# A change to a kernel

A Trainium2 kernel in raw Bass. Each change is traced through the code before it is run; then its result is given, and at the end why.

## The inputs

From the reference program:

~~~python
kernel_name = 'mk_vit_tower_cls_d1_tok_img1024_r4_2eb281'
~~~

The reference program's inputs, by name, type and shape:

~~~text
x: float32 [16, 3, 256, 256]
cls_tok: float32 [1, 1, 256]
L0_attn_in_proj_w: float32 [768, 256]
L0_attn_in_proj_b: float32 [768]
L0_attn_out_w: float32 [256, 256]
L0_attn_out_b: float32 [256]
L0_ffn_w1: float32 [1024, 256]
L0_ffn_conv_w: float32 [1024, 1, 3]
L0_ffn_conv_b: float32 [1024]
L0_ffn_w2: float32 [256, 1024]
~~~

## The kernel

This version passes the check below. Parts that the changes do not touch are left out, as marked.

~~~python
from contextlib import ExitStack
import concourse.bass as bass
from concourse import mybir
ALU = mybir.AluOpType
ACT = mybir.ActivationFunctionType
AX = mybir.AxisListType.X
F32 = mybir.dt.float32
F16 = mybir.dt.float16
BF16 = mybir.dt.bfloat16
I32 = mybir.dt.int32
P = 128
B, CH, H, W = 16, 3, 256, 256
D = 256
S = H + 1
TOPK = 27
TILE_SLOTS = ((0, 1, 2, 3), (4, 5, 6, 7), (), (8, 9), (10, 11), (12, 13), (14,), (15,), ())
GB = 4
GROUPS = B // GB
BLK = P // GB
ROWS = H // BLK
ROW9 = ROWS + 1
PAIRS = ROWS // 2
PADW = W + 2
SLOTS = 32
HEADS, HD = 16, 16
HEADS_HALF = HEADS // 2
FF = 1024
FT = FF // P
DT = D // P
# ... lines 30 to 35 left out
C_IDENT, C_IOTA, C_MEAN, C_MEANC, C_ONES = 0, 128, 256, 384, 512
# ... lines 37 to 59 left out
class Chain:
    def __init__(self, eng, sem, base=0, lag=0):
        self.eng, self.sem, self.base, self.lag, self.n = eng, sem, base, lag, 0
    def __call__(self, ins):
        self.n += 1
        ins.then_inc(self.sem, 1)
        if self.n > self.lag:
            self.eng.wait_ge(self.sem, self.base + self.n - self.lag)
    def all(self):
        self.eng.wait_ge(self.sem, self.base + self.n)
    def row(self, f):
        if f == 1:
# ... lines 72 to 78 stand in the diff
    IMG_IN = 16 * 3 * GB * CH
    OUT_DONE = 16 * (GB + 1)
    with ExitStack() as ctx:
        def sb(name, shape, dt=F32):
            return ctx.enter_context(nc.sbuf_tensor(name, shape, dt))
        def sem(name):
            return ctx.enter_context(nc.semaphore(name))
        banks = [ctx.enter_context(nc.psum_tensor(f"bank{i}", [P, 512], F32)) for i in range(8)]
        cst = sb("cst", [P, C_WIDTH])
        ident = cst[:, C_IDENT:C_IDENT + P]
# ... lines 89 to 95 left out
        h9 = sb("h9", [P, ROW9, D])
        ycls = sb("ycls", [P, 1, D])
        out9 = sb("out9", [P, ROW9, D])
        win = sb("win", [P, DT, 3 * D])
# ... lines 100 to 103 left out
        bv_row = sb("bv_row", [P, D])
# ... lines 105 to 108 left out
        e9 = sb("e9", [P, ROW9])
        small = sb("small", [P, 16, ROW9])
# ... lines 111 to 115 left out
        xT = sb("xT", [P, DT, GB, S])
# ... lines 117 to 121 left out
        def arena(name, words):
            mem, used = sb(name, [P, words]), [0]
            def take(n):
                used[0] += n
                assert used[0] <= words, (name, used)
                return mem[:, used[0] - n:used[0]]
# ... lines 128 to 130 left out
        take, again = arena("arena1", 18 * CH * W)
# ... lines 132 to 135 left out
        ln = [take(ROW9 * D).rearrange("p (r w) -> p r w", w=D) for _ in range(4)]
        diag = take(ROW9 * P).rearrange("p (r n) -> p r n", r=ROW9)
        take, again = arena("arena2", FT * ROW9 * P)
        stage, stage2 = take(FT * D), take(FT * D)
        again()
        y8 = take(ROWS * D).rearrange("p (r w) -> p r w", w=D)
# ... lines 142 to 156 stand in the diff
        def fq_tile(t):
            room = f4[:, t - 1, :, :, :].rearrange("p j b r -> p (j b r)") if t else xT.rearrange("p t b n -> p (t b n)")
            return room[:, 0:ROW9 * P // 2].bitcast(BF16)
        gpad = sb("gpad", [P, 4, S + 2])
        ydw = xT.rearrange("p t b n -> p (t b) n")
        clsT = sb("clsT", [P, DT])
        vcls = sb("vcls", [1, D])
# ... lines 164 to 169 left out
        def y_row(j):
            return y8[:, j, :] if j < ROWS else ycls[:, 0, :]
# ... lines 172 to 176 left out
        const_in = sem("const_in")
# ... lines 178 to 187 left out
        vnorm = sem("vnorm"); vtiles = sem("vtiles"); vquant = sem("vquant")
        h_saved = sem("h_saved")
        vcls_psum = sem("vcls_psum"); sum2 = sem("sum2"); mean2 = sem("mean2")
# ... lines 191 to 198 left out
        rstep = sem("rstep"); rstepsq = sem("rstepsq")
        root_in = sem("root_in"); root_seed = sem("root_seed")
# ... lines 201 to 206 stand in the diff
        onehot_ready = sem("onehot_ready")
        yT_psum = sem("yT_psum"); yT_taken = sem("yT_taken")
        clsT_psum = sem("clsT_psum"); clsT_taken = sem("clsT_taken")
        qtok_psum = sem("qtok_psum"); qtok_taken = sem("qtok_taken")
        mean_psum = sem("mean_psum")
        q_psum = sem("q_psum"); q_taken = sem("q_taken")
        ohT_psum = sem("ohT_psum"); ohT_taken = sem("ohT_taken")
        k_psum = sem("k_psum"); k_taken = sem("k_taken")
        v_psum = sem("v_psum"); v_taken = sem("v_taken")
        qbd_ready = sem("qbd_ready")
        score_psum = sem("score_psum"); score_max = sem("score_max")
        exps = sem("exps"); attn_ready = sem("attn_ready")
        attnT_psum = sem("attnT_psum"); attnT_taken = sem("attnT_taken")
# ... lines 220 to 223 left out
        diag_ready = sem("diag_ready"); row_psum = sem("row_psum"); row_taken = sem("row_taken")
# ... lines 225 to 229 left out
        fq_ready = sem("fq_ready"); o_psum = sem("o_psum"); o_taken = sem("o_taken")
        out_ready = sem("out_ready"); out_done = sem("out_done")
        A0, A1, B0, B1, C0, C1, T0, T1 = banks
# ... lines 233 to 238 left out
        def _(sp):
            def load_images(g):
                for b in range(GB):
                    lo = b * BLK
                    for c in range(CH):
                        body = x[bass.ds((g * GB + b) * CH + c, 1), :, :].rearrange("o (p r) w -> (o p) r w", r=ROWS)
                        sp.dma_start(img[lo:lo + BLK, c, 1:ROWS + 1, 1:W + 1], body).then_inc(img_in, 16)
# ... lines 246 to 250 left out
            sp.dma_start(h9[:, ROWS, :], cls_tok[0:1, :].to_broadcast([P, D])).then_inc(const_in, 16)
# ... lines 252 to 257 left out
            sp.dma_start(win[:, :, :], w_in.rearrange("(t p) n -> p t n", p=P)).then_inc(const_in, 16)
            sp.dma_start(wout[:, :, :], w_out.rearrange("(t p) n -> p t n", p=P)).then_inc(const_in, 16)
            sp.dma_start(bin_col[:, :], b_qk).then_inc(const_in, 16)
            sp.dma_start(bv_row[:, :], b_v[0:1, :].to_broadcast([P, D])).then_inc(const_in, 16)
            sp.dma_start(bo_row[:, :], b_out[0:1, :].to_broadcast([P, D])).then_inc(const_in, 16)
            sp.dma_start(cw[:, :, :], conv_w).then_inc(const_in, 16)
            sp.dma_start(cb[:, :], conv_b).then_inc(const_in, 16)
            def group(g, first=False, last=False):
# ... lines 266 to 268 left out
                if first:
                    sp.wait_ge(e_ready, 1)
                    sp.dma_start(ec_dram, e9[0:1, ROWS:ROW9]).then_inc(e_out, 16)
# ... lines 272 to 274 left out
                sp.dma_start(e_dram, e9[:, 0:ROWS]).then_inc(e_out, 16)
                sp.wait_ge(e_out, g * 16 + 32)
                sp.dma_start(topk[:, 0, 1:S], e_dram.rearrange("(b r) j -> b (r j)", b=GB)).then_inc(erow_in, 16)
# ... lines 278 to 280 left out
                sp.dma_start(s_dram.rearrange("(b r) j -> b (r j)", b=GB), topk[:, 4, 1:S]).then_inc(slots_out, 16)
# ... lines 282 to 286 left out
                sp.dma_start(slot9[:, ROWS:ROW9], c_dram).then_inc(slot9_in, 16)
# ... lines 288 to 307 left out
        def _(dve):
# ... lines 309 to 313 left out
            def bc(a, n):
                return a.unsqueeze(2).to_broadcast([a.shape[0], a.shape[1], n])
            def hi(out_, in_):
                return v.tensor_scalar(out_.bitcast(I32), in_.bitcast(I32), HI_MASK, None, ALU.bitwise_and)
            def tt(o, a, b, op):
                return v.tensor_tensor(o, a, b, op)
# ... lines 320 to 334 left out
            def exact_root(step, val, o, n_root):
                rows = val.shape[1]
                r, hr, sh, sl, t = (small[:, k, 0:rows] for k in range(8, 13))
                dve.wait_ge(root_seed, n_root)
# ... lines 339 to 345 left out
                step(tt(r, r, t, ALU.subtract))
                step(tt(t, sl, sl, ALU.mult))
                step(tt(r, r, t, ALU.subtract))
                step(tt(r, r, hr, ALU.mult))
                step(tt(o, o, r, ALU.add))
            def rows_of(lo, hi_):
                return [a[:, 0:hi_ - lo, :] for a in ln]
            def norm_mean(step, lo, hi_):
# ... lines 354 to 382 stand in the diff
                rows_stt(d, qh, sdl, d, ALU.add)
                rows_stt(d, ql, sdh, d, ALU.add)
# ... lines 385 to 392 stand in the diff
                v.tensor_scalar(e9[:, lo:hi_], e9[:, lo:hi_], 1.0, None, ALU.mult).then_inc(e_ready, 1)
            def px(row, w):
# ... lines 395 to 397 left out
            def magnitude_rows(g, i, slot):
# ... lines 399 to 409 left out
                for f in F:
                    gy = tmp[f][1]
                    u.row(f)
                    tt(gy, gy, px(2 * i + f + 2, 2), ALU.subtract).then_inc(gy_ready, 1)
# ... lines 414 to 470 left out
                for f in F:
                    a, b, mx, mn, mh, ml, t = tmp[f]
                    u.row(f)
                    stt(b, b, -QGRID, t, ALU.add, ALU.subtract).then_inc(ratio, 1)
                slot(3)
                for f in F:
                    a, b, mx, uu = tmp[f][0:4]
                    dve.wait_ge(rgrid, n2 + f + 1)
                    stt(a, uu, -RGRID, b, ALU.add, ALU.subtract).then_inc(resid, 1)
# ... lines 480 to 508 left out
                for f in F:
                    s1, xp = tmp[f][5:7]
                    u.row(f)
                    tt(xp, s1, sh16[:, f], ALU.subtract).then_inc(rstep, 1)
# ... lines 513 to 572 left out
            def ffn_quantize(step, gf, meanwhile_1, meanwhile_2):
                am, sc, dq = small2[:, 0, :], small2[:, 1, :], small2[:, 2, :]
                for b in range(GB):
                    dve.wait_ge(f_ready, gf * GB + b + 1)
                    ins = v.tensor_reduce(fmax[:, :, b, :], f4[:, :, :, b, :].rearrange("p t j r -> p j r t"), AX, ALU.max,
                                          apply_absolute_value=True)
                ins.then_inc(fmax_ready, 1)
                meanwhile_1()
                for k in range(3):
                    dve.wait_ge(fmaxT_psum, gf * 3 + k + 1)
                    bank = (T0, T1, C0)[k]
                    nr = (4, 4, 1)[k]
                    v.tensor_reduce(am[:, 4 * k:4 * k + nr], bank[:, 0:nr * P].rearrange("p (r n) -> p r n", n=P),
                                    AX, ALU.max).then_inc(fmaxT_taken, 1)
                dve.wait_ge(fmaxT_taken, gf * 3 + 3)
                step(v.tensor_scalar(am, am, 1e-5, None, ALU.max))
                step(v.reciprocal(sc, am))
                step(v.tensor_scalar(sc, sc, 127.0, None, ALU.mult))
                step(v.tensor_scalar(dq, am, alpha[:, 1:2], None, ALU.mult))
                tt(onehot[:, :, :], ident.unsqueeze(1).to_broadcast([P, ROW9, P]), bc(sc, P), ALU.mult).then_inc(diag2_ready, 1)
                meanwhile_2()
                dve.wait_ge(row2_taken, gf * 3 + 3)
                u = Chain(dve, vquant, gf * QUANT_STEPS, lag=1)
                f3 = f4.rearrange("p t j b r -> p t (j b r)")
                for t in range(FT + 1):
                    if t < FT:
                        u(tt(f3[:, t, :], f3[:, t, :], s2B.rearrange("p j b r -> p (j b r)"), ALU.mult))
                    else:
                        u.all()
                    if t > 0:
                        u(v.tensor_scalar(fq_tile(t - 1), f3[:, t - 1, :], ROUND, ROUND, ALU.add, ALU.subtract))
                assert u.n == QUANT_STEPS, u.n
                u.all()
                v.memset(small[:, 13, 0:1], 0.0).then_inc(fq_ready, 1)
            def ffn_result(step, gf):
                dq = small2[:, 2, :]
                for k in range(5):
# ... lines 610 to 614 left out
                    ins.then_inc(o_taken, 1)
                dve.wait_ge(o_taken, gf * 5 + 5)
                v.memset(small[:, 15, 0:1], 0.0).then_inc(out_ready, 1)
# ... lines 618 to 620 left out
            def select(step, g):
# ... lines 622 to 624 left out
                src = er
                for k in range(4):
                    settle()
                    step(v.max(best[:, k, :], src))
                    if k < 3:
                        settle()
                        step(v.match_replace(ew, best[:, k, :], src, -1.0))
                        src = ew
# ... lines 633 to 641 left out
                step(stt(slot, cum, -float(SLOTS), tk, ALU.add, ALU.mult))
                step(v.tensor_scalar(slot, slot, col(K_ROWBASE, GB), None, ALU.add))
                v.tensor_copy(clsslot[:, :], slot[:, 0:1].to_broadcast([GB, BLK])).then_inc(slots_ready, 1)
            def slots_to_onehots(step, g):
                dve.wait_ge(slot9_in, g * 32 + 32)
                step(tt(onehot[:, :, :], iota.unsqueeze(1).to_broadcast([P, ROW9, P]), bc(slot9[:, :], P), ALU.is_equal))
# ... lines 648 to 659 stand in the diff
                             bc(mask_h, SLOTS), ALU.mult)
                ins.then_inc(qbd_ready, 1)
            def score_maxima(step, g, b):
                nb = g * GB + b
                for hg in range(4):
                    dve.wait_ge(score_psum, nb * 4 + hg + 1)
                    ins = v.tensor_reduce(sm[:, 0, hg:hg + 1], (C0, C1, T0, T1)[hg][:, 0:S], AX, ALU.max, negate=True)
                step(ins)
                v.tensor_scalar(sm[:, 1, :], sm[:, 0, :], 0.25, None, ALU.mult).then_inc(score_max, 1)
            def attention_weights(step, g, b):
                nb = g * GB + b
                dve.wait_ge(exps, nb * 4 + 4)
                step(v.reciprocal(sm[:, 3, :], sm[:, 2, :]))
                for hg in range(4):
                    v.tensor_scalar(attn[:, hg, :], attn[:, hg, :], sm[:, 3, hg:hg + 1], None, ALU.mult).then_inc(attn_ready, 1)
            def context(step, g, b):
# ... lines 676 to 682 stand in the diff
                    v.tensor_reduce(ctxT[:, t, b * SLOTS:(b + 1) * SLOTS],
                                    ctxm[:, t, :, :].rearrange("p h q -> p q h"), AX, ALU.add).then_inc(ctxT_ready, 1)
            def attend(step, g):
                dve.wait_ge(osel_psum, g + 1)
                step(stt(osel, A0[:, 0:D], col(K_KEEP), bo_row[:, :], ALU.mult, ALU.add))
                dve.wait_ge(mean_psum, g + 1)
                stt(osel, A1[:, 0:D], 1.0 / S, osel, ALU.mult, ALU.add).then_inc(osel_ready, 1)
# ... lines 690 to 710 left out
                for r_ in range(ROW9):
                    ins = v.tensor_scalar(z[:, r_, :], z[:, r_, :], sc[:, r_:r_ + 1], ROUND, ALU.mult, ALU.add)
                step(ins)
# ... lines 714 to 720 stand in the diff
            def first_rows(step, g):
                dve.wait_ge(img_in, g * IMG_IN + IMG_IN)
                for f in range(2):
                    step(edge_row(edge[:, f], f))
                settle()
# ... lines 726 to 756 stand in the diff
            with dve.Fori(0, PAIRS) as i:
                magnitude_rows(0, i, lambda k: None)
            step = Chain(dve, vstep0)
            dve.wait_ge(table_in, 16)
            dve.wait_ge(const_in, 16 * 8)
            step(v.tensor_copy(identb[:, :], ident))
# ... lines 763 to 767 left out
            for k, (raw, dst) in enumerate(((stage, w1q), (stage2, w2q))):
                a = alpha[:, k:k + 1]
                dve.wait_ge(wsum, k + 1)
                step(v.tensor_scalar(a, (C0, C1)[k][:, 0:1], 1.0 / (FF * D), 1e-5, ALU.mult, ALU.max))
                step(v.reciprocal(small[:, 0, 0:1], a))
                step(v.tensor_scalar(raw, raw, small[:, 0, 0:1], ROUND, ALU.mult, ALU.add))
                step(v.tensor_scalar(raw, raw, ROUND, -1.0, ALU.subtract, ALU.max))
# ... lines 775 to 787 stand in the diff
            settle()
            assert norm_step.n == NORM_STEPS + 1, norm_step.n
            with dve.Fori(1, GROUPS) as g:
                gl = g - 1
                norm_step = Chain(dve, vnorm, g * NORM_STEPS + 1)
                step = Chain(dve, vstep, gl * G_STEPS)
                first_rows(norm_step, g)
                magnitude_rows(g, 0, slots_0(step, gl))
                magnitude_rows(g, 1, slots_1(step, gl))
                context(step, gl, 3)
                attend(step, gl)
                settle()
                with dve.Fori(0, 2) as j:
# ... lines 801 to 818 stand in the diff
            attend(step, gl)
            settle()
# ... lines 821 to 826 left out
            ffn_quantize(step, gl, lambda: None, lambda: None)
            ffn_result(step, gl)
# ... lines 829 to 839 stand in the diff
                for f in F:
                    b = tmp[f][1]
                    act.wait_ge(gy_ready, n2 + f + 1)
                    s.activation(b, b, ACT.Abs)
                for f in F:
                    s.activation(edge[:, f], edge[:, 2 + f], ACT.Copy).then_inc(edge_moved, 1)
# ... lines 846 to 852 left out
                for f in F:
                    mx, t = tmp[f][2], tmp[f][6]
                    act.wait_ge(maxima, n2 + f + 1)
                    s.activation(t, mx, ACT.Square).then_inc(astep, 1)
# ... lines 857 to 861 left out
                for f in F:
                    b = tmp[f][1]
                    act.wait_ge(quot, n2 + f + 1)
                    s.activation(b, b, ACT.Copy, bias=QGRID, scale=-1.0).then_inc(qgrid, 1)
                slot(2)
                for f in F:
                    b, uu = tmp[f][1], tmp[f][3]
                    act.wait_ge(ratio, n2 + f + 1)
                    s.activation(uu, b, ACT.Copy, bias=RGRID).then_inc(rgrid, 1)
                for f in F:
                    uu, hsq = tmp[f][3:5]
                    act.wait_ge(rgrid, n2 + f + 1)
                    s.activation(hsq, uu, ACT.Square, bias=col(K_NRGRID)).then_inc(hisq, 1)
                for f in F:
                    a, lsq = tmp[f][0], tmp[f][5]
                    act.wait_ge(resid, n2 + f + 1)
                    s.activation(lsq, a, ACT.Square).then_inc(residsq, 1)
# ... lines 879 to 885 left out
                for f in F:
                    rsq = tmp[f][0]
                    act.wait_ge(root16, n2 + f + 1)
                    s.activation(rsq, sh16[:, f], ACT.Square).then_inc(root16sq, 1)
                slot(6)
                for f in F:
                    xsq, xp = tmp[f][1], tmp[f][6]
                    act.wait_ge(rstep, n2 + f + 1)
                    s.activation(xsq, xp, ACT.Square).then_inc(rstepsq, 1)
                slot(7)
                slot(8)
            def ffn_tiles(gf, j, k):
# ... lines 898 to 903 left out
                if k in (2, len(TILE_SLOTS) - 1):
                    half = 0 if k == 2 else 1
                    nb = gf * GB + 2 * j + half + 1
                    act.wait_ge(y_conv, nb)
                    fb = f4[:, :, :, bass.ds(2 * j + half, 1), :].rearrange("p t j o r -> p t j (o r)")
                    s.activation(fb[:, :, 0:ROWS, :], ydw[:, :, 1:S].rearrange("p t (r j) -> p t j r", j=ROWS), ACT.Silu)
                    s.activation(fb[:, :, ROWS, :], ydw[:, :, 0:1].to_broadcast([P, FT, BLK]), ACT.Silu).then_inc(f_ready, 1)
                    act.wait_ge(f_ready, nb)
                    s.activation(idle[:, half:half + 1], clsT[:, 0:1], ACT.Copy)
            def ffn_scales(gf):
                for k in range(3):
                    nr = (4, 4, 1)[k]
                    act.wait_ge(row2_psum, gf * 3 + k + 1)
# ... lines 917 to 923 stand in the diff
                    if i == 0:
                        for c in range(DT):
                            s.activation(xT[:, c, :, 0:1], clsT[:, c:c + 1].unsqueeze(1).to_broadcast([P, GB, 1]), ACT.Copy)
                    s.activation(xT[:, t, :, 1 + k * P:1 + (k + 1) * P].rearrange("p b (j r) -> p b j r", j=4),
                                 (T0, T1)[i % 2][:, :].rearrange("p (j b r) -> p b j r", j=4, b=GB),
                                 ACT.Copy).then_inc(yT_taken, 1)
# ... lines 930 to 936 stand in the diff
                    act.wait_ge(ohT_psum, g * 3 + k + 1)
                    s.activation(onehotT[:, 4 * k:4 * k + nr, :],
                                 (T0, T1, B1)[k][:, 0:nr * P].rearrange("p (r n) -> p r n", n=P),
                                 ACT.Copy).then_inc(ohT_taken, 1)
# ... lines 941 to 947 stand in the diff
                for hg in range(4):
                    s.activation(attn[:, hg, :], (C0, C1, T0, T1)[hg][:, 0:S], ACT.Exp, scale=0.25,
                                 bias=sm[:, 1, hg:hg + 1], accum_out=sm[:, 2, hg:hg + 1]).then_inc(exps, 1)
# ... lines 951 to 961 stand in the diff
            def attend(g):
                total, nmean, sq, rms = (token[:, k, :] for k in range(4))
                for k in range(5):
                    act.wait_ge(res_taken, g * 5 + k + 1)
                    for r_ in range(2 * k, min(2 * k + 2, ROW9)):
                        ins = s.activation(ln[1][:, r_, :], out9[:, r_, :], ACT.Copy, accum_out=total[:, r_:r_ + 1])
# ... lines 968 to 974 left out
                s.activation(rms, sq, ACT.Sqrt, scale=1.0 / D, bias=col(K_EPS)).then_inc(root2, 1)
# ... lines 976 to 988 left out
                for k in range(3):
                    act.wait_ge(row_psum, g * 3 + k + 1)
                    bank = (B0, B1, C0)[k]
                    if k < 2:
                        for j in range(4):
                            ins = s.activation(row_cols(rowB[:, :, :], 4 * k + j),
                                               bank[:, j * P:(j + 1) * P].rearrange("p (b r) -> p b r", b=GB), ACT.Copy)
                    else:
                        ins = s.activation(rowB[:, :, 0:1], bank[:, 0:P:BLK].unsqueeze(2), ACT.Copy)
# ... lines 998 to 1029 stand in the diff
                magnitude_rows(g, 0, slots_0(gl))
                magnitude_rows(g, 1, slots_1(gl))
# ... lines 1032 to 1045 stand in the diff
                for k in range(len(TILE_SLOTS)):
                    ffn_tiles(gl, j, k)
            ffn_scales(gl)
        @block.tensor
        def _(pe):
            mm = nc.tensor.matmul
            tr = nc.tensor.transpose
            pe.wait_ge(const_in, 16 * 8)
            for k in range(2):
                pe.wait_ge(wabs, k + 1)
                mm((C0, C1)[k][:, 0:1], ones, alpha[:, k:k + 1], start=True, stop=True).then_inc(wsum, 1)
            pe.wait_ge(e_ready, 1)
            for t in range(DT):
                tr((A0, A1)[t][:, 0:P], y_row(ROWS)[:, t * P:(t + 1) * P], ident).then_inc(clsT_psum, 1)
            pe.wait_ge(clsT_taken, DT)
            for k in range(DT):
                ins = mm(B0[0:1, 0:D], clsT[:, k:k + 1], win[:, k, 2 * D:3 * D], start=(k == 0), stop=(k == DT - 1))
            ins.then_inc(vcls_psum, 1)
            def feed_forward(g):
                pe.wait_ge(zT_taken, g * 3 + 3)
                pe.wait_ge(row_taken, g * 3 + 3)
                for b in range(GB):
# ... lines 1068 to 1082 left out
                for k in range(3):
                    for j in range((4, 4, 1)[k]):
                        ins = mm((B0, B1, C1)[k][:, j * P:(j + 1) * P], ones, onehot[:, 4 * k + j, :], start=True, stop=True)
# ... lines 1086 to 1088 left out
                for k in range(5):
                    for r in range(2 * k, min(2 * k + 2, ROW9)):
                        for t in range(FT):
                            ins = mm((A0, A1, C0, C1, B0)[k][:, (r % 2) * D:(r % 2 + 1) * D],
                                     fq_tile(t)[:, r * P:(r + 1) * P], w2q[:, t, :], start=(t == 0), stop=(t == FT - 1))
                    ins.then_inc(o_psum, 1)
            def transposed(g):
                pe.wait_ge(e_ready, g + 2)
                pe.wait_ge(clsT_taken, 2)
                for i in range(4):
                    t, k = i // 2, i % 2
                    if i >= 2:
                        pe.wait_ge(yT_taken, g * 4 + i - 1)
# ... lines 1102 to 1169 stand in the diff
                ins.then_inc(mean_psum, 1)
                pe.wait_ge(ctxT_ready, g * (2 * GB) + 2 * GB)
                for k in range(DT):
                    ins = mm(A0[:, 0:D], ctxT[:, k, :], wout[:, k, :], start=(k == 0), stop=(k == DT - 1))
# ... lines 1174 to 1190 left out
                for k in range(3):
                    for j in range((4, 4, 1)[k]):
                        ins = mm((B0, B1, C0)[k][:, j * P:(j + 1) * P], ones, diag[:, 4 * k + j, :], start=True, stop=True)
                    ins.then_inc(row_psum, 1)
            transposed(0)
            with pe.Fori(1, GROUPS) as g:
                attention(g - 1)
                feed_forward(g - 1)
                transposed(g)
            attention(GROUPS - 1)
            feed_forward(GROUPS - 1)
def build(nc, arrays):
    def inp(name, shape):
        return nc.dram_tensor(name, shape, F32, kind="ExternalInput").ap()
    args = [inp(n, a.shape) for n, a in arrays.items()]
    out = nc.dram_tensor("out", (B, S, D), F32, kind="ExternalOutput").ap()
# ... lines 1207 to 1234 left out
~~~

## The check

Each version is built for the chip and then run in the instruction-level simulator with its race detector on. The run must end, and the outputs must be finite and agree with the reference within bounds. A version can fail by a data race, a semaphore race, a deadlock, NaN or inf, wrong values, a read of memory that it has not written, or a refusal by the build. The simulator fills memory that was never written with NaN and refuses most reads of bytes that still belong to an earlier tile.

## Change 1, to the kernel above

~~~diff
--- before.py
+++ after.py
@@ -72,7 +72,7 @@
             self.all()
 def tower_kernel(nc, x, cls_tok, w_in, b_qk, b_v, w_out, b_out, w1, conv_w, conv_b, w2, const, out):
     U_STEPS = 60
-    NORM_STEPS = 56
+    NORM_STEPS = 52
     G_STEPS = 40
     TILE_STEPS = 30
     QUANT_STEPS = 2 * FT
@@ -142,15 +142,15 @@
         qtokT = take(DT * P).rearrange("p (t n) -> p t n", t=DT)
         qT = take(DT * P).rearrange("p (t n) -> p t n", t=DT)
         onecls = take(P)
-        kT = take(DT * S).rearrange("p (t n) -> p t n", t=DT)
-        V = take(2 * D).rearrange("p (t n) -> p t n", t=2)
+        kT = take(2 * DT * S).rearrange("p (f t n) -> p f t n", f=2, t=DT)
+        V = take(2 * 2 * D).rearrange("p (f t n) -> p f t n", f=2, t=2)
         qbd = take(DT * HEADS_HALF * SLOTS).rearrange("p (t h q) -> p t h q", t=DT, q=SLOTS)
         attn = take(4 * S).rearrange("p (g n) -> p g n", g=4)
         attnT = take(2 * 2 * 2 * P).rearrange("p (f t n) -> p f t n", f=2, t=2)
         attnT2 = take(2 * 2 * P).rearrange("p (f n) -> p f n", f=2)
         ctxm = take(DT * HEADS_HALF * SLOTS).rearrange("p (t h q) -> p t h q", t=DT, q=SLOTS)
         ctxT = take(DT * P).rearrange("p (t n) -> p t n", t=DT)
-        osel = take(D)
+        osel = qtokT.rearrange("p t n -> p (t n)")
         sm = take(4 * 4).rearrange("p (k g) -> p k g", k=4)
         again()
         f4 = take(FT * ROW9 * P).rearrange("p (t j b r) -> p t j b r", t=FT, j=ROW9, b=GB)
@@ -201,6 +201,7 @@
         wabs = sem("wabs"); wsum = sem("wsum")
         root2 = sem("root2")
         ctxT_ready = sem("ctxT_ready")
+        d_ready = sem("d_ready"); squares = sem("squares")
         y_ready = sem("y_ready"); e_ready = sem("e_ready")
         e_out = sem("e_out"); erow_in = sem("erow_in")
         slots_ready = sem("slots_ready"); slots_out = sem("slots_out"); slot9_in = sem("slot9_in")
@@ -354,29 +355,35 @@
                 rows = hi_ - lo
                 mean = small[:, 0, 0:rows]
                 ordered_sum(step, rows, h9[:, lo:hi_, :], 16, mean)
-                step(v.tensor_scalar(mean, mean, 1.0 / D, None, ALU.mult))
-            def norm_variance(step, lo, hi_):
+                step(v.tensor_scalar(mean, mean, -1.0 / D, None, ALU.mult))
+            def norm_variance(step, lo, hi_, n_root):
                 rows = hi_ - lo
                 d, q, qh, ql = rows_of(lo, hi_)
                 mean, var = small[:, 0, 0:rows], small[:, 1, 0:rows]
-                step(tt(d, h9[:, lo:hi_, :], bc(mean, D), ALU.subtract))
-                step(tt(q, d, d, ALU.mult))
+                for j in range(rows):
+                    v.tensor_scalar(d[:, j, :], h9[:, lo + j, :], mean[:, j:j + 1], None, ALU.add).then_inc(d_ready, 1)
+                dve.wait_ge(squares, n_root)
                 ordered_sum(step, rows, q, 8, var)
                 v.tensor_scalar(var, var, 1.0 / D, EPS, ALU.mult, ALU.add).then_inc(root_in, 1)
             def norm_rows(step, lo, hi_, yy, n_root, before_y=None):
                 rows = hi_ - lo
                 d, q, qh, ql = rows_of(lo, hi_)
                 mean, var, sd, rsd, sdh, sdl, ssq, nrsd = (small[:, k, 0:rows] for k in range(8))
-                def rows_stt(o, a, s, b, op1):
+                def rows_stt(o, a, s, b, op1, ready=None):
                     for j in range(rows):
                         ins = stt(o[:, j, :], a[:, j, :], s[:, j:j + 1], b[:, j, :], ALU.mult, op1)
-                    step(ins)
+                        if ready is not None:
+                            ins.then_inc(ready, 1)
+                    if ready is None:
+                        step(ins)
                 exact_root(step, var, sd, n_root)
                 step(v.reciprocal(rsd, sd))
                 step(v.tensor_scalar(nrsd, rsd, -1.0, None, ALU.mult))
                 step(hi(sdh, sd))
                 step(tt(sdl, sd, sdh, ALU.subtract))
-                step(tt(q, d, bc(rsd, D), ALU.mult))
+                for j in range(rows):
+                    ins = v.tensor_scalar(q[:, j, :], d[:, j, :], rsd[:, j:j + 1], None, ALU.mult)
+                step(ins)
                 step(hi(qh, q))
                 step(tt(ql, q, qh, ALU.subtract))
                 rows_stt(d, qh, sdh, d, ALU.subtract)
@@ -385,8 +392,8 @@
                 rows_stt(d, ql, sdl, d, ALU.add)
                 if before_y is not None:
                     before_y()
-                rows_stt(yy, d, nrsd, q, ALU.add)
-                step(tt(q, yy, yy, ALU.mult))
+                rows_stt(yy, d, nrsd, q, ALU.add, y_ready)
+                dve.wait_ge(squares, n_root + 1)
                 ordered_sum(step, rows, q, 8, ssq)
                 v.tensor_scalar(ssq, ssq, 1.0, None, ALU.mult).then_inc(root_in, 1)
                 exact_root(step, ssq, e9[:, lo:hi_], n_root + 1)
@@ -648,12 +655,16 @@
                 v.tensor_scalar(onecls, onehot[:, ROWS, :], col(K_FIRST), None, ALU.mult).then_inc(onehot_ready, 1)
             def selected_tokens(step, g):
                 dve.wait_ge(qtok_psum, g + 1)
-                v.tensor_copy(qtokT, A0[:, 0:DT * P].rearrange("p (t n) -> p t n", t=DT)).then_inc(qtok_taken, 1)
-            def values_queries(step, g, b):
+                v.tensor_copy(qtokT, C0[:, 0:DT * P].rearrange("p (t n) -> p t n", t=DT)).then_inc(qtok_taken, 1)
+            def values(step, g, b):
                 dve.wait_ge(v_psum, g * GB + b + 1)
-                tt(V, B0[:, :].rearrange("p (t n) -> p t n", t=2),
+                tt(V[:, b % 2], B0[:, :].rearrange("p (t n) -> p t n", t=2),
                    bv_row[:, :].unsqueeze(1).to_broadcast([P, 2, D]), ALU.add).then_inc(v_taken, 1)
-                dve.wait_ge(q_taken, g * 2 + 2)
+            def queries(step, g, b):
+                if b == 0:
+                    dve.wait_ge(q_taken, g * 2 + 2)
+                else:
+                    dve.wait_ge(score_psum, (g * GB + b) * 4)
                 for t in range(DT):
                     ins = tt(qbd[:, t, :, :],
                              qT[:, t, b * SLOTS:(b + 1) * SLOTS].unsqueeze(1).to_broadcast([P, HEADS_HALF, SLOTS]),
@@ -676,7 +687,7 @@
                 nb = g * GB + b
                 for t in range(DT):
                     dve.wait_ge(ctx_psum, nb * 2 + t + 1)
-                    tt(ctxm[:, t, :, :], (C0, C1)[t][:, 0:HEADS_HALF * SLOTS].rearrange("p (h q) -> p h q", q=SLOTS),
+                    tt(ctxm[:, t, :, :], (T0, T1)[t][:, 0:HEADS_HALF * SLOTS].rearrange("p (h q) -> p h q", q=SLOTS),
                        bc(mask_h, SLOTS), ALU.mult).then_inc(ctx_taken, 1)
                 for t in range(DT):
                     dve.wait_ge(ctx_taken, nb * 2 + t + 1)
@@ -714,7 +725,6 @@
                 v.tensor_scalar(zq[:, :, :], z, ROUND, None, ALU.subtract).then_inc(zq_ready, 1)
                 tt(diag[:, :, :], ident.unsqueeze(1).to_broadcast([P, ROW9, P]), bc(dq, P), ALU.mult).then_inc(diag_ready, 1)
                 dve.wait_ge(zq_ready, g + 1)
-                dve.wait_ge(row_psum, g * 3 + 3)
             def norm_tokens(step, g, before_y=None):
                 norm_rows(step, 0, ROWS, y8, g * 2 + 3, before_y)
                 dve.wait_ge(e_ready, g + 2)
@@ -726,31 +736,35 @@
             def slots_0(step, g):
                 def slot(k):
                     if k == -1: select(step, g)
-                    if k == 0: slots_to_onehots(step, g)
+                    if k == 0:
+                        slots_to_onehots(step, g)
+                        values(step, g, 0)
                     if k == 1: selected_tokens(step, g)
-                    if k == 2: values_queries(step, g, 0)
+                    if k == 2: queries(step, g, 0)
                     if k == 3: score_maxima(step, g, 0)
-                    if k == 5: attention_weights(step, g, 0)
-                    if k == 7:
+                    if k == 5: values(step, g, 1)
+                    if k == 6: attention_weights(step, g, 0)
+                    if k == 7: queries(step, g, 1)
+                    if k == 8:
                         context(step, g, 0)
-                        values_queries(step, g, 1)
-                    if k == 8:
-                        score_maxima(step, g, 1)
                         dve.wait_ge(h_saved, g + 1)
                 return slot
             def slots_1(step, g):
                 def slot(k):
-                    if k == -2: attention_weights(step, g, 1)
+                    if k == -2: score_maxima(step, g, 1)
                     if k == 0:
-                        context(step, g, 1)
-                        values_queries(step, g, 2)
-                    if k == 1: score_maxima(step, g, 2)
-                    if k == 2: attention_weights(step, g, 2)
-                    if k == 4:
-                        context(step, g, 2)
-                        values_queries(step, g, 3)
-                    if k == 6: score_maxima(step, g, 3)
-                    if k == 7: attention_weights(step, g, 3)
+                        attention_weights(step, g, 1)
+                        values(step, g, 2)
+                        queries(step, g, 2)
+                    if k == 2: context(step, g, 1)
+                    if k == 3: score_maxima(step, g, 2)
+                    if k == 5:
+                        attention_weights(step, g, 2)
+                        values(step, g, 3)
+                        queries(step, g, 3)
+                    if k == 6: context(step, g, 2)
+                    if k == 7: score_maxima(step, g, 3)
+                    if k == 8: attention_weights(step, g, 3)
                 return slot
             norm_step = Chain(dve, vnorm)
             first_rows(norm_step, 0)
@@ -775,13 +789,13 @@
                 step(v.tensor_scalar(dst.rearrange("p t n -> p (t n)"), raw, 1.0, None, ALU.min))
             step(v.tensor_scalar(alpha[:, :], alpha[:, :], 1.0 / 127.0, None, ALU.mult))
             norm_mean(step, ROWS, ROW9)
-            norm_variance(step, ROWS, ROW9)
+            norm_variance(step, ROWS, ROW9, 1)
             norm_rows(step, ROWS, ROW9, ycls[:, :, :], 1)
             v.memset(gpad[:, :, :], 0.0).then_inc(gpad_zero, 1)
             dve.wait_ge(gpad_zero, 1)
             dve.wait_ge(e_ready, 1)
             norm_mean(norm_step, 0, ROWS)
-            norm_variance(norm_step, 0, ROWS)
+            norm_variance(norm_step, 0, ROWS, 3)
             norm_tokens(norm_step, 0)
             dve.wait_ge(vcls_psum, 1)
             norm_step(tt(vcls[:, :], B0[0:1, 0:D], bv_row[0:1, :], ALU.add))
@@ -801,18 +815,22 @@
                     w = Chain(dve, vtiles, (gl * 2 + j) * TILE_STEPS, lag=1)
                     magnitude_rows(g, 2 + j, lambda k: ffn_tiles(w, gl, j, k) if k >= 0 else None)
                     assert w.n == TILE_STEPS, w.n
-                ffn_quantize(step, gl, lambda: norm_mean(norm_step, 0, ROWS), lambda: norm_variance(norm_step, 0, ROWS))
+                ffn_quantize(step, gl, lambda: norm_mean(norm_step, 0, ROWS), lambda: norm_variance(norm_step, 0, ROWS, g * 2 + 3))
                 norm_tokens(norm_step, g, lambda: dve.wait_ge(o_psum, gl * 5 + 5))
                 ffn_result(step, gl)
                 assert (norm_step.n, step.n) == (NORM_STEPS, G_STEPS), (norm_step.n, step.n)
             gl = GROUPS - 1
             step = Chain(dve, vstep, gl * G_STEPS)
+            values(step, gl, 0)
             select(step, gl)
             slots_to_onehots(step, gl)
             selected_tokens(step, gl)
+            queries(step, gl, 0)
             for b in range(GB):
-                values_queries(step, gl, b)
                 score_maxima(step, gl, b)
+                if b < GB - 1:
+                    values(step, gl, b + 1)
+                    queries(step, gl, b + 1)
                 attention_weights(step, gl, b)
                 context(step, gl, b)
             dve.wait_ge(h_saved, gl + 1)
@@ -829,11 +847,18 @@
         @block.scalar
         def _(act):
             s = nc.scalar
-            def roots_of(base, lo, hi_):
-                act.wait_ge(root_in, base)
-                s.activation(small[:, 2, 0:hi_ - lo], small[:, 1, 0:hi_ - lo], ACT.Sqrt).then_inc(root_seed, 1)
-                act.wait_ge(root_in, base + 1)
-                s.activation(e9[:, lo:hi_], small[:, 6, 0:hi_ - lo], ACT.Sqrt).then_inc(root_seed, 1)
+            def norm_squares(src, ready, base, rows):
+                for j in range(rows):
+                    act.wait_ge(ready, base + j + 1)
+                    ins = s.activation(ln[1][:, j, :], src[:, j, :], ACT.Square)
+                ins.then_inc(squares, 1)
+            def norm_roots(n_root, base, lo, hi_, yy):
+                rows = hi_ - lo
+                act.wait_ge(root_in, n_root)
+                s.activation(small[:, 2, 0:rows], small[:, 1, 0:rows], ACT.Sqrt).then_inc(root_seed, 1)
+                norm_squares(yy, y_ready, base, rows)
+                act.wait_ge(root_in, n_root + 1)
+                s.activation(e9[:, lo:hi_], small[:, 6, 0:rows], ACT.Sqrt).then_inc(root_seed, 1)
             def magnitude_rows(g, i, slot):
                 n2 = (g * PAIRS + i) * 2
                 F = range(2)
@@ -917,7 +942,7 @@
                     s.activation(s2B[:, 4 * k:4 * k + nr, :, :].rearrange("p j b r -> p (j b r)"),
                                  (B0, B1, C1)[k][:, 0:nr * P], ACT.Copy).then_inc(row2_taken, 1)
             def norm_tokens(g):
-                roots_of(g * 2 + 3, 0, ROWS)
+                norm_roots(g * 2 + 3, g * ROWS + 1, 0, ROWS, y8)
                 for i in range(4):
                     t, k = i // 2, i % 2
                     act.wait_ge(yT_psum, g * 4 + i + 1)
@@ -930,7 +955,7 @@
             def queries(g):
                 for t in range(DT):
                     act.wait_ge(q_psum, g + 1)
-                    s.activation(qT[:, t, :], B0[:, t * P:(t + 1) * P], ACT.Identity,
+                    s.activation(qT[:, t, :], C1[:, t * P:(t + 1) * P], ACT.Identity,
                                  bias=bin_col[:, t:t + 1]).then_inc(q_taken, 1)
                 for k in range(3):
                     nr = (4, 4, 1)[k]
@@ -941,7 +966,7 @@
             def keys(g, b):
                 for t in range(DT):
                     act.wait_ge(k_psum, (g * GB + b) * 2 + t + 1)
-                    s.activation(kT[:, t, :], (A0, A1)[t][:, 0:S], ACT.Identity,
+                    s.activation(kT[:, b % 2, t, :], (A0, A1)[t][:, 0:S], ACT.Identity,
                                  bias=bin_col[:, DT + t:DT + t + 1]).then_inc(k_taken, 1)
             def exponentials(g, b):
                 act.wait_ge(score_max, g * GB + b + 1)
@@ -951,11 +976,11 @@
             def weights_transposed(g, b):
                 nb = g * GB + b
                 for f in range(2):
-                    act.wait_ge(attnT_psum, nb * 4 + 2 * f + 1)
-                    s.activation(attnT[:, f, :, :], (A0, A1)[f][:, :].rearrange("p (t n) -> p t n", t=2),
+                    act.wait_ge(attnT_psum, nb * 3 + f + 1)
+                    s.activation(attnT[:, f, :, :], (C0, C1)[f][:, :].rearrange("p (t n) -> p t n", t=2),
                                  ACT.Copy).then_inc(attnT_taken, 1)
-                    act.wait_ge(attnT_psum, nb * 4 + 2 * f + 2)
-                    s.activation(attnT2[0:1, f, :], (B0, B1)[f][0:1, 0:2 * P], ACT.Copy).then_inc(attnT_taken, 1)
+                act.wait_ge(attnT_psum, nb * 3 + 3)
+                s.activation(attnT2[0:1, :, :].rearrange("p f n -> p (f n)"), B1[0:1, :], ACT.Copy).then_inc(attnT_taken, 1)
             def save_tokens(g):
                 act.wait_ge(slot9_in, g * 32 + 32)
                 s.activation(out9[:, :, :], h9[:, :, :], ACT.Copy).then_inc(h_saved, 1)
@@ -998,32 +1023,36 @@
                     ins.then_inc(row_taken, 1)
             def slots_0(g):
                 def slot(k):
+                    if k == 0: keys(g, 0)
                     if k == 1: queries(g)
-                    if k == 2: keys(g, 0)
                     if k == 3: exponentials(g, 0)
                     if k == 4: save_tokens(g)
-                    if k == 5: weights_transposed(g, 0)
-                    if k == 7: keys(g, 1)
-                    if k == 8: exponentials(g, 1)
+                    if k == 5: keys(g, 1)
+                    if k == 6: weights_transposed(g, 0)
                 return slot
             def slots_1(g):
                 def slot(k):
-                    if k == -2: weights_transposed(g, 1)
-                    if k == 0: keys(g, 2)
-                    if k == 1: exponentials(g, 2)
-                    if k == 2: weights_transposed(g, 2)
-                    if k == 4: keys(g, 3)
-                    if k == 6: exponentials(g, 3)
-                    if k == 7: weights_transposed(g, 3)
+                    if k == -2: exponentials(g, 1)
+                    if k == 0:
+                        weights_transposed(g, 1)
+                        keys(g, 2)
+                    if k == 3: exponentials(g, 2)
+                    if k == 5:
+                        weights_transposed(g, 2)
+                        keys(g, 3)
+                    if k == 7: exponentials(g, 3)
+                    if k == 8: weights_transposed(g, 3)
                 return slot
             act.wait_ge(table_in, 16)
             with act.Fori(0, PAIRS) as i:
                 magnitude_rows(0, i, lambda k: None)
             act.wait_ge(const_in, 16 * 8)
-            roots_of(1, ROWS, ROW9)
+            norm_squares(ln[0], d_ready, 0, 1)
+            norm_roots(1, 0, ROWS, ROW9, ycls)
             for t in range(DT):
                 act.wait_ge(clsT_psum, t + 1)
                 s.activation(clsT[:, t:t + 1], (A0, A1)[t][:, 0:1], ACT.Copy).then_inc(clsT_taken, 1)
+            norm_squares(ln[0], d_ready, 1, ROWS)
             norm_tokens(0)
             with act.Fori(1, GROUPS) as g:
                 gl = g - 1
@@ -1032,14 +1061,18 @@
                 attend(gl)
                 with act.Fori(0, 2) as j:
                     magnitude_rows(g, 2 + j, lambda k: ffn_tiles(gl, j, k) if k >= 0 else None)
+                norm_squares(ln[0], d_ready, g * ROWS + 1, ROWS)
                 ffn_scales(gl)
                 norm_tokens(g)
             gl = GROUPS - 1
+            keys(gl, 0)
             queries(gl)
-            save_tokens(gl)
             for b in range(GB):
-                keys(gl, b)
                 exponentials(gl, b)
+                if b == 0:
+                    save_tokens(gl)
+                if b < GB - 1:
+                    keys(gl, b + 1)
                 weights_transposed(gl, b)
             attend(gl)
             with act.Fori(0, 2) as j:
@@ -1102,68 +1135,74 @@
                     for j in range(4):
                         ins = tr((T0, T1)[i % 2][:, j * P:(j + 1) * P], y_row(4 * k + j)[:, t * P:(t + 1) * P], ident)
                     ins.then_inc(yT_psum, 1)
+            def keys_values(g, b):
+                if b > 0:
+                    pe.wait_ge(k_taken, (g * GB + b) * 2)
+                    pe.wait_ge(v_taken, g * GB + b)
+                for t in range(DT):
+                    for k in range(DT):
+                        ins = mm((A0, A1)[t][:, 0:S], win[:, k, D + t * P:D + (t + 1) * P], xT[:, k, b, :],
+                                 start=(k == 0), stop=(k == DT - 1))
+                    ins.then_inc(k_psum, 1)
+                for m in range(2):
+                    lo, hi_ = 1 + m * P, 1 + (m + 1) * P
+                    for k in range(DT):
+                        ins = mm(B0[:, m * D:(m + 1) * D], xT[:, k, b, lo:hi_], win[:, k, 2 * D:3 * D],
+                                 start=(k == 0), stop=(k == DT - 1))
+                ins.then_inc(v_psum, 1)
             def attention(g):
+                pe.wait_ge(yT_taken, g * 4 + 4)
+                keys_values(g, 0)
                 pe.wait_ge(onehot_ready, g + 1)
-                pe.wait_ge(const_in, 16 * 8)
                 for t in range(DT):
                     for j in range(ROW9):
                         rhs = onehot[:, j, :] if j < ROWS else onecls
-                        ins = mm(A0[:, t * P:(t + 1) * P], y_row(j)[:, t * P:(t + 1) * P], rhs,
+                        ins = mm(C0[:, t * P:(t + 1) * P], y_row(j)[:, t * P:(t + 1) * P], rhs,
                                  start=(j == 0), stop=(j == ROWS))
                 ins.then_inc(qtok_psum, 1)
-                pe.wait_ge(qtok_taken, g + 1)
-                for t in range(DT):
-                    for k in range(DT):
-                        ins = mm(B0[:, t * P:(t + 1) * P], win[:, k, t * P:(t + 1) * P], qtokT[:, k, :],
-                                 start=(k == 0), stop=(k == DT - 1))
-                ins.then_inc(q_psum, 1)
-                pe.wait_ge(yT_taken, g * 4 + 4)
                 for k in range(3):
                     nr = (4, 4, 1)[k]
                     for j in range(nr):
                         ins = tr((T0, T1, B1)[k][:, j * P:(j + 1) * P], onehot[:, 4 * k + j, :], ident)
                     ins.then_inc(ohT_psum, 1)
+                pe.wait_ge(qtok_taken, g + 1)
+                for t in range(DT):
+                    for k in range(DT):
+                        ins = mm(C1[:, t * P:(t + 1) * P], win[:, k, t * P:(t + 1) * P], qtokT[:, k, :],
+                                 start=(k == 0), stop=(k == DT - 1))
+                ins.then_inc(q_psum, 1)
                 for b in range(GB):
                     nb = g * GB + b
+                    pe.wait_ge(qbd_ready, nb + 1)
+                    pe.wait_ge(k_taken, nb * 2 + 2)
                     if b == 0:
-                        pe.wait_ge(q_taken, g * 2 + 2)
                         pe.wait_ge(ohT_taken, g * 3 + 3)
-                    for t in range(DT):
-                        for k in range(DT):
-                            ins = mm((A0, A1)[t][:, 0:S], win[:, k, D + t * P:D + (t + 1) * P], xT[:, k, b, :],
-                                     start=(k == 0), stop=(k == DT - 1))
-                        ins.then_inc(k_psum, 1)
-                    for m in range(2):
-                        lo, hi_ = 1 + m * P, 1 + (m + 1) * P
-                        for k in range(DT):
-                            ins = mm(B0[:, m * D:(m + 1) * D], xT[:, k, b, lo:hi_], win[:, k, 2 * D:3 * D], start=(k == 0), stop=(k == DT - 1))
-                    ins.then_inc(v_psum, 1)
-                    pe.wait_ge(qbd_ready, nb + 1)
-                    if b > 0:
+                    else:
+                        pe.wait_ge(attnT_taken, nb * 3)
                         pe.wait_ge(ctx_taken, nb * 2)
-                    pe.wait_ge(k_taken, nb * 2 + 2)
                     for hg in range(4):
                         mm((C0, C1, T0, T1)[hg][:, 0:S],
                            qbd[:, hg // 2, 4 * (hg % 2):4 * (hg % 2) + 4, :].rearrange("p h q -> p (h q)"),
-                           kT[:, hg // 2, :], start=True, stop=True).then_inc(score_psum, 1)
-                    pe.wait_ge(v_taken, nb + 1)
+                           kT[:, b % 2, hg // 2, :], start=True, stop=True).then_inc(score_psum, 1)
+                    if b < GB - 1:
+                        keys_values(g, b + 1)
                     for f in range(2):
                         pe.wait_ge(attn_ready, nb * 4 + 2 * f + 2)
                         for m in range(2):
                             for k in range(2):
-                                ins = tr((A0, A1)[f][:, (2 * m + k) * P:(2 * m + k + 1) * P],
+                                ins = tr((C0, C1)[f][:, (2 * m + k) * P:(2 * m + k + 1) * P],
                                          attn[:, 2 * f + k, 1 + m * P:1 + (m + 1) * P], ident)
                         ins.then_inc(attnT_psum, 1)
-                        for k in range(2):
-                            ins = tr((B0, B1)[f][0:1, k * P:(k + 1) * P], attn[:, 2 * f + k, 0:1], ident)
-                        ins.then_inc(attnT_psum, 1)
+                    for hg in range(4):
+                        ins = tr(B1[0:1, hg * P:(hg + 1) * P], attn[:, hg, 0:1], ident)
+                    ins.then_inc(attnT_psum, 1)
+                    pe.wait_ge(attnT_taken, nb * 3 + 3)
+                    pe.wait_ge(v_taken, nb + 1)
                     for f in range(2):
-                        pe.wait_ge(attnT_taken, nb * 4 + 2 * f + 2)
-                        dst = (C0, C1)[f][:, 0:2 * P]
+                        dst = (T0, T1)[f][:, 0:2 * P]
                         for m in range(2):
-                            mm(dst, V[:, m, f * P:(f + 1) * P], attnT[:, f, m, :], start=(m == 0), stop=False)
+                            mm(dst, V[:, b % 2, m, f * P:(f + 1) * P], attnT[:, f, m, :], start=(m == 0), stop=False)
                         mm(dst, vcls[0:1, f * P:(f + 1) * P], attnT2[0:1, f, :], start=False, stop=True).then_inc(ctx_psum, 1)
-                    pe.wait_ge(attnT_taken, nb * 4 + 4)
                 for j in range(ROW9):
                     m = C_MEAN if j < ROWS else C_MEANC
                     ins = mm(A1[:, 0:D], cst[:, m:m + P], y_row(j), start=(j == 0), stop=(j == ROWS))
~~~

### Trace

Step 1. The hunks, in order.
- NORM_STEPS 56 to 52.
- `kT` and `V` gain a two-way leading axis; `osel` becomes a view of `qtokT`.
- New semaphores `d_ready`, `squares`.
- `norm_mean` is negated; `norm_variance` and `norm_rows` hand the squares into `ln[1]` to ScalarE, with row counts on `d_ready` and `y_ready`.
- `selected_tokens` reads C0 instead of A0; `values_queries` is split; `context` reads T0/T1 instead of C0/C1.
- `attend` on DVE loses `row_psum`.
- The slot schedules on DVE and ACT are rearranged.
- ACT: `norm_squares`, `norm_roots`, `qT` from C1, attnT from C0/C1, attnT2 from B1, three `attnT_taken` per image.
- PE: `keys_values` on A0, A1, B0 moves ahead of `onehot_ready`; the tail uses C0/C1/B1 and T0/T1.

Step 2. Norm chain count. Steps removed: `step(tt(d...))` and `step(tt(q, d, d...))` in `norm_variance`, plus the y step and `step(tt(q, yy, yy...))` in `norm_rows`. The `q` multiply keeps one step. That is four fewer, and 56 - 4 = 52 agrees.

Step 3. Do the `squares`, `d_ready` and `y_ready` numbers meet?
- Class row: DVE raises `d_ready` to 1, and ACT `norm_squares(ln[0], d_ready, 0, 1)` waits 1 and raises `squares` to 1, which is `n_root` = 1. Its y row raises `y_ready` to 1 and `squares` to 2 = `n_root + 1`.
- Group 0: base 1, rows 8, so ACT waits 2 to 9; `squares` goes to 3, then 4, and DVE waits 3 and 4.
- Group 3: base 25, waits 26 to 33; `squares` 9 and 10, with `g * 2 + 3` = 9.

All meet on the printed increments. Whether a left-out line also uses `y_ready` is not shown.

Step 4. May ACT overwrite `ln[1]` while DVE still reads `q`? `rows_stt(yy, d, nrsd, q, ALU.add, y_ready)` raises `y_ready` once per row j, and ACT writes row j only after count base + j + 1. The rows are disjoint, so this closes on `act.wait_ge(ready, base + j + 1)`. Reading `d` afterwards on DVE is covered by `dve.wait_ge(squares, n_root)`, since ACT has seen every `d_ready`.

Step 5. Could `norm_squares` ahead of `ffn_scales` deadlock? DVE raises `diag2_ready` and then runs `meanwhile_2`, writing `d` and waiting on `squares`. ACT has already finished the FFN tiles and waits only for `d_ready`. PE supplies `fmaxT_psum` without ACT on the printed lines. No cycle is seen.

Step 6. The removed `dve.wait_ge(row_psum, g * 3 + 3)` protected whatever PE still reads from arena1, `diag` among it, before `magnitude_rows(g, 2)` writes its temporaries. ACT waits for `row_psum` in its own `attend` before its `magnitude_rows`, so DVE writes that follow the Abs result are ordered. The earliest DVE writes are partly in left-out lines 399 to 409, and the layout is in 132 to 135. This stays open and carries no weight.

Step 7. The new head of `attention`:

`pe.wait_ge(yT_taken, g * 4 + 4)`
`keys_values(g, 0)`
`pe.wait_ge(onehot_ready, g + 1)`

With b = 0 the branch `if b > 0` is skipped, so no further wait stands before the first matmuls into A0 and A1 and then `mm(B0[:, m * D:(m + 1) * D], ...)`. The question is who last read those three banks, and whether `yT_taken` implies that the read has finished.

Trip g = 0, bank B0. PE puts the class value into `B0[0:1, 0:D]` and raises `vcls_psum`. The reader is DVE: `norm_tokens(norm_step, 0)`, then `dve.wait_ge(vcls_psum, 1)`, then `norm_step(tt(vcls[:, :], B0[0:1, 0:D], ...))`.

PE meanwhile runs `transposed(0)`, which waits `e_ready` 2 and `clsT_taken` 2. `e_ready` 2 is raised at the end of `norm_rows`, inside `norm_tokens`, so before the vcls add is issued. The transposes go to T0/T1, and ACT copies them with `yT_taken` 1 to 4 after waiting only on `yT_psum` in that loop. Nothing on ACT before this waits for the vcls add. So `yT_taken` 4 says nothing about the read of B0 by DVE.

In the old code `attention(0)` began at `onehot_ready` 1, raised by DVE in `slots_to_onehots`, after the vcls add had been waited for by its chain. That wait now stands behind `keys_values(0, 0)`. The PE write of B0 and the DVE read of B0 are unordered.

Step 8. Trip g = 1, the middle case. `feed_forward(0)` ends with matmuls into `(A0, A1, C0, C1, B0)[k]` and `o_psum`. DVE runs `norm_tokens(norm_step, 1, ...)`, which raises `e_ready` to 3, and only afterwards `ffn_result(step, 0)`, the side that raises `o_taken`; its reading lines 610 to 614 are left out.

PE passes `e_ready` 3 in `transposed(1)`, passes `yT_taken` 8, and writes A0, A1, B0 in `keys_values(1, 0)`. Neither the printed `transposed`, nor the ACT `norm_tokens`, nor the head of `attention` waits for `o_taken`. Trip g = 3 is the same shape, with `yT_taken` 16. This is a second loss of order behind the one fully printed in step 7.

Step 9. Does the chip or simulator hold the write back? The Trainium skill's PSUM page states that the hardware does not arbitrate between engines: a TensorE write and a VectorE read on the same bank and quadrant at once is a collision. The B0 matmul writes all partitions, including partition 0 that vcls is read from, so the quadrant is shared. Same-queue order cannot help, as these are two engines joined only by semaphores.

Step 10. Remaining PE places, for image nb = 0 of group 0.
- Scores write C0, C1, T0, T1 after `qbd_ready` 1 (behind `q_taken` 2, so C1 is read) and `ohT_taken` 3. C0 is covered by `qtok_taken`.
- `keys_values(0, 1)` waits `k_taken` 2 and `v_taken` 1, which free A0, A1, B0.
- attnT writes C0, C1 after `attn_ready` 2 and 4; `attention_weights` first waits `exps` 4, so the scores are read.
- B1 is free after `ohT_taken`.
- Context writes T0, T1 after `attnT_taken` 3.
- The next scores wait `attnT_taken` 3 and `ctx_taken` 2.
- `kT` half 0 is rewritten for b = 2 after `k_psum` of b = 2, which PE issues after scores b = 0.
- `qbd` for b = 1 waits `score_psum` 4.

Step 11. `osel` as a view of `qtokT`: q matmuls are the last readers, and `osel_psum` comes after the context, so the overwrite is ordered. `vcls` itself is read by PE behind `onehot_ready`, which follows the add, so only its PSUM source is exposed.

Step 12. Weighing. The counts and the inner bank rotation hold. The early `keys_values(g, 0)` loses the order that `onehot_ready` gave, met first at group 0 on B0 against the vcls add, then at each later group against the reading out of the FFN result. The missing order exists on every schedule, though wrong numbers need the matmul to arrive early. The forecast is a report of a data race in PSUM, on B0 first, ahead of any value comparison.

Verdict before the run: it fails with a data race (chance of passing: 6 in 100).

### Result

The version failed with a data race.

~~~text
PsumBankConflict: PSUM bank conflict (core 0): PE WRITE(bank2) and the earlier DVE READ(bank2) both use PSUM bank 2, partitions 0-31, and nothing orders them: the earlier instruction is DVE instruction #496 and engine PE is only synchronized with DVE instructions through #495.
Prior Instruction I-1165 : DVE TensorTensor wait:S[vcls_psum]>=1 out=[dt.float32@vcls_set:[[256, 1], [1, 256]]] in=[dt.float32@bank2_set:[[512, 1], [1, 256]], dt.float32@bv_row_set:[[256, 1], [1, 256]]] op=AluOpType.add  update:S[vnorm]++1
Current Instruction I-4766 :  PE Matmult out=[dt.float32@bank2_set:[[512, 128], [1, 256]]] in=[dt.float32@win_set+512:[[1536, 128], [1, 256]], dt.float32@xT_set+1:[[2056, 128], [1, 128]]] start_tensor_calc=True stop_tensor_calc=False tile_size=(128, 128) tile_position=(0, 0) 
~~~

## Trying a fix

Step 7 found it: bank2 is B0, DVE #496 (I-1165) is the `vcls` add, and PE I-4766 is the first value matmul of `keys_values(0, 0)`, synchronized only through #495. Step 8 names the same slip with `o_taken` in later groups; both orders need a wait.

~~~diff
--- before.py
+++ after.py
@@ -1153,4 +1153,5 @@
             def attention(g):
                 pe.wait_ge(yT_taken, g * 4 + 4)
+                pe.wait_ge(o_taken, g * 5)
                 keys_values(g, 0)
                 pe.wait_ge(onehot_ready, g + 1)
@@ -1233,4 +1234,5 @@
                     ins.then_inc(row_psum, 1)
             transposed(0)
+            pe.wait_ge(vnorm, NORM_STEPS + 1)
             with pe.Fori(1, GROUPS) as g:
                 attention(g - 1)
~~~

The `vcls` add is step `NORM_STEPS + 1` = 53 of `vnorm`, whose chain has lag 0, so later increments follow the counted ones. Five `o_taken` per group make `g * 5` free A0, A1 and B0. Neither DVE step needs the matmuls now held back, so no cycle appears. The main risk is a hidden second fault, above all the removed `row_psum` wait over temporaries whose layout is left out. Chance of passing: 77 in 100.

The patched version passed the check.

The run confirms that the two waits together leave no order missing that the check reports; the patched version was not run on a chip, and neither wait was tested alone. The patch cures the fault and keeps the hoist ahead of `onehot_ready`. The key matmuls into A0 and A1 now also wait for the `vcls` add and for the last take from B0. The forecast's doubt about `row_psum` did not show in the run.

## Why change 1 failed

The rule comes from the Trainium skill's PSUM page: the hardware neither arbitrates nor stalls, and a TensorE write and a VectorE read on one bank and quadrant at once collide. Before the change `onehot_ready` stood ahead of the first write to B0 in `attention`, and DVE raises it only after settling the `vcls` add and, in later groups, after `ffn_result`. A chip would be harmed if the two accesses overlap, and also if the value matmul writes B0 before the add has read it, since `vcls` then takes wrong values; neither was tried on a chip.

The trace in hindsight. Step 7 decided it: `yT_taken` 4 does not imply that DVE has read B0. Recounted and right: 56 - 4 = 52; `squares` 9 and 10 with `d_ready` waits 26 to 33 at group 3; `yT_taken` 8 and 16; `attnT_taken` 3 per image.

Step 8's second loss, the missing `o_taken`, is likely real: no printed wait orders PE after `ffn_result`. The reading lines 610 to 614 are left out and no run names it; the patched version adds that wait. Step 6 rested on left-out lines; its doubt about `row_psum` is answered for the simulator only, since the patched version passes with that wait still removed. Step 5 leaned partly on left-out PE lines, step 11 on the unprinted `osel_psum` increment.

To carry over. When an engine's work is hoisted above a wait, list for each PSUM bank or SBUF buffer it writes the last accesses by other engines, and check that the remaining waits follow those accesses themselves, not just an earlier instruction of the same engine.
